# A change to a kernel

A Trainium2 kernel in raw Bass. Each change is traced through the code before it is run; then its result is given, and at the end why.

## The inputs

From the reference program:

~~~python
kernel_name = 'mk_xattn_ffn_d2_seqx_r8_b9f777'
~~~

The reference program's inputs, by name, type and shape:

~~~text
x: float32 [4, 256, 128]
ctx_1024: float32 [4, 256, 128]
L0_xattn_w_cq: float32 [128]
L0_xattn_b_cq: float32 []
L0_xattn_w_c: float32 [128]
L0_xattn_b_c: float32 []
L0_xattn_w_q: float32 [128]
L0_xattn_b_q: float32 []
L0_xattn_W_l: float32 [128, 512]
L0_xattn_b_l: float32 [128]
L0_ffn_Wg: float32 [128, 8]
L0_ffn_W1: float32 [8, 128, 256]
L0_ffn_W2: float32 [8, 128, 256]
L0_ffn_W3: float32 [8, 256, 128]
L1_xattn_W_q: float32 [128, 128]
L1_xattn_W_k: float32 [128, 128]
L1_xattn_W_v: float32 [128, 128]
L1_xattn_W_o: float32 [128, 128]
L1_xattn_b_o: float32 [128]
L1_ffn_kernel: bfloat16 [128, 128]
L1_ffn_input_scale: float32 [1]
L1_ffn_kernel_scale: float32 [1]
L1_ffn_bias: bfloat16 [128]
~~~

## The kernel

This version passes the check below. Parts that the changes do not touch are left out, as marked.

~~~python
import concourse.bass as bass
from concourse import mybir
from contextlib import ExitStack
P = 128
BATCH, SEQ = 4, 256
TOK = BATCH * SEQ
NT = TOK // P
TPB = SEQ // P
HALF = TOK // 2
TPH = NT // 2
E, HID = 8, 256
HB = HID // P
HALVES = ((0, TPH), (TPH, NT))
CHUNKS = ((0, TPH), (TPH, NT - TPB), (NT - TPB, NT))
UNITS = 2 * E
HEADS, HD = 16, 8
HPG = 4
G = HEADS // HPG
QUAD = 32
SHIFT_ROW = 24
WARM_UP = 4
EPS = 1e-5
ATT_SCALE = HD ** -0.5
C_AQ, C_AK, C_ONE, C_IOTA, C_ID = 0, 1, 2, 3, 3 + E
C_ZERO = C_IOTA
N_CONST = C_ID + P
S_WCQ, S_WQ, S_B, S_SIN, S_SK, N_SMALL = 0, 1, 2, 5, 6, 7
def build(nc, x_d, ctx_d, ctxT_d, small_d, wc_d, const_d, wl_d, bl_d, wg_d, w12_d, w3_d,
# ... lines 29 to 32 left out
    ALU = mybir.AluOpType
    ACT = mybir.ActivationFunctionType
    AX = mybir.AxisListType
    stack = ExitStack()
    with stack:
        def sb(name, shape, dt=fp32):
            return stack.enter_context(nc.sbuf_tensor(name, shape, dt))
        def sem(name):
            return stack.enter_context(nc.semaphore(name))
        def plain(ap):
            return ap.bitcast(fp32)
# ... lines 44 to 52 left out
        raw = sb("raw", [P, E * 2 * HID + E * HB * P])
# ... lines 54 to 62 left out
        fb = sb("fb", [P, P], bf16)
        xs = sb("xs", [P, NT, P])
# ... lines 65 to 108 left out
        qs, qa = (keyed[:, (G * HPG + G * n) * SEQ:(G * HPG + G * (n + 1)) * SEQ]
                  .rearrange("p (g q) -> p g q", g=G) for n in range(2))
        N_PROBS = HPG * TPB * SEQ
        probs = raw[:, 0:2 * N_PROBS].rearrange("p (u h k q) -> p u h k q", u=2, h=HPG, k=TPB)
        rest = sb("rest", [P, (4 + G) * SEQ])
        ks = rest[:, 0:2 * SEQ].rearrange("p (u k) -> p u k", u=2)
        hiQ = rest[:, 2 * SEQ:3 * SEQ]
# ... lines 116 to 123 left out
        f16, xq = (cpT[:, n * HALF:(n + 1) * HALF].bitcast(bf16) for n in range(2))
        xqT, fovf = ctxT[:, 0:HALF].bitcast(bf16), ctxT[:, HALF:TOK].bitcast(fp16)
        vflat = vall[:, :, :].rearrange("p t d -> p (t d)")
        yb, yz = (vflat[:, n * HALF:(n + 1) * HALF].bitcast(bf16) for n in range(2))
        fv = ccT
        fe = attT[:, 0:2, :, :].rearrange("p a b c -> p (a b c)")
        fq = attT[:, 2:4, :, :].rearrange("p a b c -> p (a b c)")
# ... lines 131 to 133 left out
        res = cT[:, :].rearrange("p (t d) -> p t d", t=NT)
        lone = {i: stack.enter_context(nc.psum_tensor(f"bank{i}", [P, 512], fp32)) for i in (0, 1, 2, 7)}
        pair = [stack.enter_context(nc.psum_tensor(f"banks{i}{i + 1}", [P, 1024], fp32)) for i in (3, 5)]
# ... lines 137 to 141 left out
        names = """
# ... lines 143 to 147 left out
          route_s uv_ps silu_s hid_s
           y_ps y_w x3T_ps x3T_hi x3T_lo proj_ps q_hi k_hi qs_s ks_s km_act bo_added
          km_pool s1_ps s1_max mT_ps qa_s s2_ps p_s v_s pv_ps o_ev oT_ps den_s ao_s aoT_ps aoT_ev wo_ps x3_s
          rs_s kv_s kovf_s fv_s q_s ovf_s f_s r_s r_pool q_pool nmr_s yz_pool out_pool xq_s fT_ps fT_ev f_ps y_s
          yz_s out_s""".split()
        S = {n: sem(n) for n in names}
        block = stack.enter_context(nc.Block())
        @block.sync
        def _(sp):
            for h in range(2):
                tiles = slice(*HALVES[h])
                sp.dma_start(xs[:, tiles, :], x_d[:, tiles, :]).then_inc(S[f"ld_x{h}"], 16)
            sp.dma_start(ctxT[:, :], ctxT_d).then_inc(S["ld_ctx"], 16)
            sp.dma_start(ctx[:, :, :], ctx_d).then_inc(S["ld_ctx"], 16)
            sp.dma_start(wl[:, :, :], wl_d).then_inc(S["ld_wl"], 16)
            sp.wait_ge(S["ld_x1"], 16)
            sp.wait_ge(S["ld_const"], 16)
            sp.dma_start(w12raw, w12_d).then_inc(S["ld_w12"], 16)
            sp.wait_ge(S["ld_ctx"], 32)
            sp.dma_start(w3raw, w3_d).then_inc(S["ld_w3"], 16)
            sp.wait_ge(S["setup"], 1)
            sp.wait_ge(S["ld_w12"], 16)
            blank = negm[:, :, :, :].rearrange("p u t c -> p (u t c)").unsqueeze(1).broadcast_to([P, 2 * G, HALF])
            sp.dma_start(plain(keyed[:, 0:G * HPG * SEQ]).rearrange("p (n c) -> p n c", n=2 * G), blank)\
                .then_inc(S["km_zero"], 16)
            for c, span in enumerate(CHUNKS):
                if c == 1:
                    sp.wait_ge(S["out_pool"], 1)
                else:
                    sp.wait_ge(S["out_s"], c // 2 + 1)
                sp.dma_start(out_d[:, slice(*span), :], res[:, slice(*span), :]).then_inc(S["stored"], 16)
            sp.wait_ge(S["stored"], 16 * len(CHUNKS))
        @block.gpsimd
        def _(pool):
# ... lines 182 to 185 left out
            pool.memset(vones[:, :, :, HD:HD + 1], 1.0).then_inc(S["setup"], 1)
            def inverse_deviation(n, part, span):
                tiles = slice(*span)
                pool.wait_ge(S["mean_s"], NT * (n - 1) + span[1])
                pool.tensor_scalar(vpe[:, tiles], mv[:, tiles, 1], EPS, None, ALU.add).then_inc(S["var_s"], 1)
                pool.wait_ge(S["var_s"], 2 * (n - 1) + part + 1)
                pool.tensor_tensor(rstd[:, tiles], vpe[:, tiles], expo[:, tiles], ALU.pow).then_inc(S["rstd_s"], 1)
                pool.wait_ge(S["rstd_s"], 2 * (n - 1) + part + 1)
# ... lines 194 to 240 left out
            def masked_keys(m, g, first):
                pool.wait_ge(S["ks_s"], m + 1)
                if not first:
                    pool.wait_ge(S["s2_ps"], 2 * (m - 3))
                for j in range(2, HPG):
                    rows = slice(QUAD * j, QUAD * (j + 1))
                    pool.tensor_tensor(km[rows, g, j, :], ks[rows, g % 2, :],
                                       const[rows, C_ZERO:C_ZERO + 1].broadcast_to([QUAD, SEQ]), ALU.add)\
                        .then_inc(S["km_pool"], 1)
                    pool.wait_ge(S["km_pool"], 2 * m + j - 1)
# ... lines 251 to 278 left out
            cols = slice(0, CHUNKS[0][1] * P)
            pool.wait_ge(S["f_s"], 4)
            pool.tensor_tensor(fq[:, cols], fv[:, cols], fe[:, cols], ALU.add).then_inc(S["r_pool"], 1)
            inverse_deviation(4, 2, CHUNKS[2])
            pool.wait_ge(S["r_pool"], 1)
            pool.tensor_tensor(fq[:, cols], fq[:, cols], fe[:, cols], ALU.subtract).then_inc(S["q_pool"], 1)
            cols, tiles, n = slice(CHUNKS[1][0] * P, CHUNKS[1][1] * P), slice(*CHUNKS[1]), CHUNKS[1][1] - CHUNKS[1][0]
            pool.wait_ge(S["y_s"], 2)
            pool.tensor_tensor(yz[:, cols].rearrange("p (t d) -> p t d", t=n),
                               yb[:, cols].rearrange("p (t d) -> p t d", t=n),
                               fb[:, :].unsqueeze(1).broadcast_to([P, n, P]), ALU.add).then_inc(S["yz_pool"], 1)
            pool.wait_ge(S["yz_pool"], 1)
            pool.tensor_tensor(res[:, tiles, :], xs[:, tiles, :], yz[:, cols].rearrange("p (t d) -> p t d", t=n),
                               ALU.add).then_inc(S["out_pool"], 1)
        @block.scalar
        def _(act):
            act.dma_start(const[:, :], const_d).then_inc(S["ld_const"], 16)
# ... lines 296 to 313 left out
            def w12_hi(*experts):
                act.wait_ge(S["ld_w12"], 16)
                for e in experts:
                    act.copy(w12[:, e, 0, :], w12raw[:, e, :]).then_inc(S["w12_hi"], 1)
            def turned(b):
                act.wait_ge(S["aT_ps"], b + 1)
                act.copy(attT[:, b, :, :], bk[2 + b][:, :]).then_inc(S["aT_ev2"], 1)
            def query_context(h):
                act.wait_ge(S["c2q_ps"], h + 1)
                act.copy(c2qT[:, h * HALF:(h + 1) * HALF], bk[h][:, :]).then_inc(S["c2q_ev"], 1)
# ... lines 324 to 358 left out
            def values_out(h):
                act.wait_ge(S["v_ps"], h + 1)
                act.copy(vall[:, h * TPH:(h + 1) * TPH, :], bk[6 + h][:, :]).then_inc(S["v_ev"], 1)
            def normed_hi(h):
                act.wait_ge(S["xT_ps"], h + 1)
                act.copy(xT[:, 0, h * HALF:(h + 1) * HALF], bk[4 + h][:, :]).then_inc(S["xT_hi"], 1)
# ... lines 365 to 375 left out
            def third_scaled(t):
                act.wait_ge(S["mr3"], t // TPH + 1)
                act.activation(xn[:, t, :], xs[:, t, :], ACT.Identity, scale=rstd[:, t:t + 1],
                               bias=nmr[:, t:t + 1]).then_inc(S["ln3"], 1)
            def logits_out(h):
                act.wait_ge(S["logitT_ps"], h + 1)
                act.copy(logitT[:, h * HALF:(h + 1) * HALF], bk[6][0:E, :]).then_inc(S["logitT_ev"], 1)
            def gap_tanh(h):
                tiles = slice(*HALVES[h])
                act.wait_ge(S["gap_s"], h + 1)
                act.activation(gap[:, 1, tiles], gap[:, 0, tiles], ACT.Tanh, scale=0.5).then_inc(S["gap_tanh"], 1)
            def norm_hi():
                act.wait_ge(S["x3T_ps"], 1)
                act.copy(xT[:, 0, 0:HALF], bk[6][:, :]).then_inc(S["x3T_hi"], 1)
            def later_norm_hi(b):
                act.wait_ge(S["x3T_ps"], b)
                act.copy(xT[:, 0, b * SEQ:(b + 1) * SEQ], bk[7][:, 0:SEQ]).then_inc(S["x3T_hi"], 1)
            def queries_hi(m, bank=0):
                if not (isinstance(m, int) and m == 0):
                    act.wait_ge(S["qs_s"], m)
                act.copy(hiQ.bitcast(r32), bk[bank][:, 0:SEQ]).then_inc(S["q_hi"], 1)
            def keys_hi(m, bank=0):
                if not (isinstance(m, int) and m == 0):
                    act.wait_ge(S["ks_s"], m)
                act.activation(hiK.bitcast(r32), bk[bank][:, SEQ:2 * SEQ], ACT.Identity,
                               bias=const[:, C_ONE:C_ONE + 1]).then_inc(S["k_hi"], 1)
            def proj_hi(m, bank=0):
                act.wait_ge(S["proj_ps"], m + 1)
                queries_hi(m, bank)
                keys_hi(m, bank)
            def masked_keys(m, g, first):
                act.wait_ge(S["ks_s"], m + 1)
                if not first:
                    act.wait_ge(S["s2_ps"], 2 * (m - 3))
                for j in range(2):
                    rows = slice(QUAD * j, QUAD * (j + 1))
                    ins = act.copy(km[rows, g, j, :], ks[rows, g % 2, :])
                ins.then_inc(S["km_act"], 1)
            def exps(m, g, r, first):
                act.wait_ge(S["s2_ps"], 2 * m + r + 1)
                if not first:
                    act.wait_ge(S["pv_ps"], m - 1)
                act.activation(probs[:, g % 2, 2 * r:2 * r + 2, :, :].rearrange("p h k q -> p (h k q)"), pair[r][:, :],
                               ACT.Exp, scale=ATT_SCALE).then_inc(S["p_s"], 1)
            def o_copy(m, g, bank=7):
                act.wait_ge(S["pv_ps"], m + 1)
                act.copy(os_[:, g, :], bk[bank][:, SEQ:2 * SEQ]).then_inc(S["o_ev"], 1)
            def act_batch(b, first, last):
                for g in range(G):
                    m = G * b + g
                    ahead = not (last and g >= 2)
                    if not first or g >= 2:
                        o_copy(m - 2, (g - 2) % G)
                    if ahead:
                        masked_keys(m + 2, (g + 2) % G, first and g < 2)
                    exps(m, g, 0, first and g < 2)
                    if first and g >= 2:
                        later_norm_hi(g)
                    if g == 2 and not first:
                        act.wait_ge(S["aoT_ps"], b)
                        act.copy(aoT[:, :], bk[7][:, 0:SEQ]).then_inc(S["aoT_ev"], 1)
                    if not (last and g >= 1):
                        proj_hi(m + 3)
                    exps(m, g, 1, first and g < 2)
                    if first and g in (1, 2):
                        for t in range(TPB * (g + 1), TPB * (g + 2)):
                            third_scaled(t)
# ... lines 443 to 466 left out
                act_batch(b, False, False)
            act_batch(BATCH - 1, False, True)
            def chunk_norm(c):
                act.wait_ge(S["nmr_s"], c + 1)
                for t in range(*CHUNKS[c]):
                    act.activation(f16[:, t * P:(t + 1) * P], xs[:, t, :], ACT.Identity, scale=rstd[:, t:t + 1],
                                   bias=nmr[:, t:t + 1]).then_inc(S["ln4_act"], 1)
            def chunk_v(c):
                cols = slice(CHUNKS[c][0] * P, CHUNKS[c][1] * P)
                if c < 2:
                    act.wait_ge(S["ln4_act"], CHUNKS[c][1])
                else:
                    act.wait_ge(S["ln4"], TPB)
                act.activation(fv[:, cols], f16[:, cols], ACT.Copy, scale=rs[:, 0:1]).then_inc(S["fv_s"], 1)
            def chunk_overflow(c):
                cols = slice(CHUNKS[c][0] * P, CHUNKS[c][1] * P)
                if c == 0:
                    act.wait_ge(S["q_pool"], 1)
                else:
                    act.wait_ge(S["q_s"], c + 1)
                act.activation(fovf[:, cols], fq[:, cols], ACT.Copy, scale=144.0).then_inc(S["ovf_s"], 1)
            def chunk_turned(c):
                cols = slice(CHUNKS[c][0] * P, CHUNKS[c][1] * P)
                n = (CHUNKS[c][1] - CHUNKS[c][0]) * P // 2
                act.wait_ge(S["fT_ps"], c + 1)
                act.copy(xqT[:, cols], bk[c][:, 0:n].bitcast(bf16)).then_inc(S["fT_ev"], 1)
            def chunk_scaled(c):
                cols = slice(CHUNKS[c][0] * P, CHUNKS[c][1] * P)
                act.wait_ge(S["f_ps"], c + 1)
                act.activation(yb[:, cols], bk[3 + c][:, 0:(CHUNKS[c][1] - CHUNKS[c][0]) * P], ACT.Copy,
                               scale=rs[:, 2:3]).then_inc(S["y_s"], 1)
            for g in range(G - 2, G):
                o_copy(G * (BATCH - 1) + g, g, g - 1)
            chunk_norm(0)
            act.wait_ge(S["aoT_ps"], BATCH)
            act.copy(aoT[:, :], bk[7][:, 0:SEQ]).then_inc(S["aoT_ev"], 1)
            chunk_v(0)
            chunk_norm(1)
            chunk_v(1)
            chunk_v(2)
            for c in range(len(CHUNKS)):
                chunk_overflow(c)
            for c in range(len(CHUNKS)):
                chunk_turned(c)
            for c in range(len(CHUNKS)):
                chunk_scaled(c)
        @block.vector
        def _(dve):
            def moments(n, span, ready):
                if n > 1 and span[0] == 0:
                    dve.wait_ge(S[f"ln{n - 1}"], NT)
                for t in range(*span):
                    ready(t)
                    dve.bn_stats(stats[:, t, :], xs[:, t, :]).then_inc(S["stats_s"], 1)
                for t in range(*span):
                    dve.wait_ge(S["stats_s"], NT * (n - 1) + t + 1)
                    dve.bn_aggr(mv[:, t, :], stats[:, t, :]).then_inc(S["mean_s"], 1)
            def scaled(n, part, span, out=xn):
                dve.wait_ge(S["mean_s"], NT * (n - 1) + span[1])
                dve.wait_ge(S["rstd_s"], 2 * (n - 1) + part + 1)
                for t in range(*span):
                    dve.tensor_scalar(out[:, t, :], xs[:, t, :], mv[:, t, 0:1], rstd[:, t:t + 1],
                                      ALU.subtract, ALU.mult).then_inc(S[f"ln{n}"], 1)
# ... lines 530 to 535 left out
            def keep(h):
                dve.wait_ge(S["cpT_ev"], h + 1)
                dve.tensor_copy(cT[:, h * HALF:(h + 1) * HALF], bk[h][:, :]).then_inc(S["cT_ev2"], 1)
# ... lines 539 to 554 left out
            def turned(b):
                dve.wait_ge(S["aT_ps"], b + 1)
                dve.tensor_copy(attT[:, b, :, :], bk[2 + b][:, :]).then_inc(S["aT_ev"], 1)
# ... lines 558 to 590 left out
            def power_of_two(v, e, scaled_s, count, base):
                dve.wait_ge(S[scaled_s], count)
                dve.tensor_scalar(e.bitcast(i32), v.bitcast(i32), 0x7F800000, None, ALU.bitwise_and)\
                    .then_inc(S["f_s"], 1)
                dve.wait_ge(S["f_s"], base + 1)
                dve.tensor_scalar(e, e, 2.0 ** -6, 1.5 * 2.0 ** 20, ALU.max, ALU.mult).then_inc(S["f_s"], 1)
                dve.wait_ge(S["f_s"], base + 2)
            def round_to_power(v, e, q, base):
                dve.tensor_tensor(q, v, e, ALU.add).then_inc(S["r_s"], 1)
                dve.wait_ge(S["r_s"], base + 1)
                dve.tensor_tensor(q, q, e, ALU.subtract).then_inc(S["q_s"], 1)
            def overflowed(dst, q, ovf, q_s, q_count, ovf_s, count):
                dve.wait_ge(S[q_s], q_count)
                dve.wait_ge(S[ovf_s], count)
                dve.scalar_tensor_tensor(dst, ovf, 0.0, q, ALU.mult, ALU.add).then_inc(S["xq_s"], 1)
# ... lines 606 to 628 left out
            def added_moments(h):
                moments(2, HALVES[h], lambda t: dve.wait_ge(S["z_add"], h + 1))
# ... lines 631 to 699 left out
            def sum_moments(h):
                moments(3, HALVES[h], lambda t: dve.wait_ge(S["y_w"], E * (h + 1)))
# ... lines 702 to 725 left out
            def maxima(m, g, pieces, first):
                for r in pieces:
                    dve.wait_ge(S["s1_ps"], 4 * m + r + 1)
                    if not first:
                        dve.wait_ge(S["mT_ps"], m - 1)
                    c0 = SHIFT_ROW + 2 * QUAD * (r % 2)
                    dve.tensor_reduce(negm[:, g % 2, r // 2, c0:c0 + QUAD + 1:QUAD],
                                      bk[1 + r % 2][:, :].rearrange("p (h k) -> p h k", h=2),
                                      AX.X, ALU.max, negate=True).then_inc(S["s1_max"], 1)
# ... lines 735 to 740 left out
            def normalise(b, t):
                bank = bk[7 * t]
                heads = bank[:, :].rearrange("p (g h r) -> p g h r", g=G, h=HPG)
                dve.wait_ge(S["oT_ps"], 2 * b + t + 1)
                dve.reciprocal(den[:, t, :, :].unsqueeze(3), heads[:, :, :, HD:HD + 1]).then_inc(S["den_s"], 1)
                dve.wait_ge(S["den_s"], 2 * b + t + 1)
                dve.tensor_tensor(ao[:, t, :].rearrange("p (g h d) -> p g h d", g=G, h=HPG),
                                  heads[:, :, :, 0:HD], den[:, t, :, :].unsqueeze(3).broadcast_to([P, G, HPG, HD]),
                                  ALU.mult).then_inc(S["ao_s"], 1)
            def add_attention(b, tiles):
                dve.wait_ge(S["wo_ps"], b + 1)
                dve.wait_ge(S["bo_added"], 2)
                dve.tensor_tensor(xs[:, tiles, :], xs[:, tiles, :],
                                  bk[7][:, 0:SEQ].rearrange("p (t d) -> p t d", t=TPB), ALU.add)\
                    .then_inc(S["x3_s"], 1)
            def dve_batch(b, first, last):
                for g in range(G):
# ... lines 758 to 775 left out
                        maxima(m + 1, (g + 1) % G, (3,), first and g == 0)
                    if g == 1 and not first:
                        normalise(b - 1, 1)
                    if g == 3 and not first:
                        tiles = bass.ds(TPB * (b - 1), TPB) if not last else slice(TPB * (b - 1), TPB * b)
                        add_attention(b - 1, tiles)
            for n in range(UNITS):
# ... lines 783 to 807 left out
            def chunk_out(c):
                cols = slice(CHUNKS[c][0] * P, CHUNKS[c][1] * P)
                tiles = slice(*CHUNKS[c])
                n = CHUNKS[c][1] - CHUNKS[c][0]
                dve.wait_ge(S["y_s"], c + 1)
                dve.tensor_tensor(yz[:, cols].rearrange("p (t d) -> p t d", t=n),
                                  yb[:, cols].rearrange("p (t d) -> p t d", t=n),
                                  fb[:, :].unsqueeze(1).broadcast_to([P, n, P]), ALU.add).then_inc(S["yz_s"], 1)
                dve.wait_ge(S["yz_s"], c // 2 + 1)
                dve.tensor_tensor(res[:, tiles, :], xs[:, tiles, :], yz[:, cols].rearrange("p (t d) -> p t d", t=n),
                                  ALU.add).then_inc(S["out_s"], 1)
            def shift(c):
                tiles = slice(*CHUNKS[c])
                dve.wait_ge(S["rstd_s"], 6 + c + 1)
                dve.scalar_tensor_tensor(nmr[:, tiles], mv[:, tiles, 0], -1.0, rstd[:, tiles], ALU.mult, ALU.mult)\
                    .then_inc(S["nmr_s"], 1)
            def chunk_power(c):
                cols = slice(CHUNKS[c][0] * P, CHUNKS[c][1] * P)
                power_of_two(fv[:, cols], fe[:, cols], "fv_s", c + 1, 2 * (c + 1))
            def chunk_rounded(c):
                cols = slice(CHUNKS[c][0] * P, CHUNKS[c][1] * P)
                round_to_power(fv[:, cols], fe[:, cols], fq[:, cols], c)
            def chunk_overflowed(c):
                cols = slice(CHUNKS[c][0] * P, CHUNKS[c][1] * P)
                q_s, q_count = ("q_pool", 1) if c == 0 else ("q_s", c + 1)
                overflowed(xq[:, cols], fq[:, cols], fovf[:, cols], q_s, q_count, "ovf_s", c + 1)
            for c in range(2):
                moments(4, CHUNKS[c], lambda t: dve.wait_ge(S["x3_s"], t // TPB + 1))
            shift(0)
            for t in range(TPB):
                normalise(BATCH - 1, t)
            shift(1)
            chunk_power(0)
            add_attention(BATCH - 1, slice(NT - TPB, NT))
            moments(4, CHUNKS[2], lambda t: dve.wait_ge(S["x3_s"], BATCH))
            chunk_power(1)
            chunk_rounded(1)
            scaled(4, 2, CHUNKS[2], f16.rearrange("p (t d) -> p t d", t=NT))
            chunk_power(2)
            chunk_rounded(2)
            for c in range(len(CHUNKS)):
                chunk_overflowed(c)
            chunk_out(0)
            chunk_out(2)
        @block.tensor
        def _(pe):
            def three(out, w, x, start, stop):
                pe.matmul(out, w[0], x[0], start=start, stop=False)
                pe.matmul(out, w[0], x[1], start=False, stop=False)
                return pe.matmul(out, w[1], x[0], start=False, stop=stop)
            def turn(ln, out, bank, h):
                for t in range(TPH):
                    pe.wait_ge(S[ln], h * TPH + t + 1)
                    ins = pe.transpose(bk[bank][:, t * P:(t + 1) * P], xn[:, h * TPH + t, :], ident)
                ins.then_inc(S[out], 1)
            def keep_warm(bank, count):
                for _ in range(count):
                    pe.matmul(bk[bank][:, 0:P], ident, ident, start=True, stop=True)
# ... lines 866 to 978 left out
            def up(n, blocks=range(HB)):
                h, e = n // E, n % E
                pe.wait_ge(S["w12_lo"], e + 1)
                cols = slice(h * HALF, (h + 1) * HALF)
                x = (xT[:, 0, cols], xT[:, 1, cols])
                for k in blocks:
                    for w, used in enumerate(("silu_s", "hid_s")):
                        if n > 0:
                            pe.wait_ge(S[used], HB * (n - 1) + k + 1)
                        c0 = w * HID + k * P
                        ins = three(bk[2 * k + w][:, :], (w12[:, e, 0, c0:c0 + P], w12[:, e, 1, c0:c0 + P]),
                                    x, True, True)
                    ins.then_inc(S["uv_ps"], 1)
# ... lines 992 to 1003 left out
            def project(m, g, b, a, late=None, bank=0):
                if a == 0:
                    pe.wait_ge(S["ks_s"], m)
                    pe.wait_ge(S["qs_s"], m)
                if late is not None:
                    pe.wait_ge(S["ao_s"], late)
                cols = slice(b * SEQ, (b + 1) * SEQ) if isinstance(b, int) else bass.ds(SEQ * b, SEQ)
                src = (xT, ctxTs)[a]
                ins = three(bk[bank][:, a * SEQ:(a + 1) * SEQ],
                            (wqk[:, 0, a, g * P:(g + 1) * P], wqk[:, 1, a, g * P:(g + 1) * P]),
                            (src[:, 0, cols], src[:, 1, cols]), True, True)
                if a == 1:
                    ins.then_inc(S["proj_ps"], 1)
            def scores(m, g, r, first):
                pe.wait_ge(S["qs_s"], m + 1)
                if r % 2 == 0:
                    pe.wait_ge(S["km_act"], m + 1)
                else:
                    pe.wait_ge(S["km_pool"], 2 * (m + 1))
                if r == 1 and not first:
                    pe.wait_ge(S["qa_s"], m)
                elif r > 1 or not first:
                    pe.wait_ge(S["s1_max"], 4 * m + r - 1)
                t, pair = r // 2, r % 2
                pe.matmul(bk[1 + r % 2][:, :], qs[:, g, t * P:(t + 1) * P],
                          km[:, g, 2 * pair:2 * pair + 2, :].rearrange("p h k -> p (h k)"),
                          start=True, stop=True).then_inc(S["s1_ps"], 1)
            def turn_maxima(m, g):
                pe.wait_ge(S["s1_max"], 4 * (m + 1))
                for t in range(TPB):
                    ins = pe.transpose(bk[2][:, t * P:(t + 1) * P], negm[:, g % 2, t, :], ident)
                ins.then_inc(S["mT_ps"], 1)
            def shifted_scores(m, g, first):
                pe.wait_ge(S["qa_s"], m + 1)
                for t in range(TPB):
                    for j in range(HPG):
                        if not first and t == 0 and j % 2 == 0:
                            pe.wait_ge(S["p_s"], 2 * (m - 1) + j // 2 + 1)
                        rows = slice(QUAD * j, QUAD * (j + 1))
                        ins = pe.matmul(bk[3 + j][:, t * SEQ:(t + 1) * SEQ], km[rows, g, j, t * P:(t + 1) * P],
                                        qa[rows, g, :], start=True, stop=True, tile_position=(QUAD * j, 0))
                        if t == TPB - 1 and j % 2:
                            ins.then_inc(S["s2_ps"], 1)
            def outputs(m, g, b, first, bank=7):
                pe.wait_ge(S["p_s"], 2 * (m + 1))
                pe.wait_ge(S["v_s"], b + 1)
                if not first and bank == 7:
                    pe.wait_ge(S["o_ev"], m)
                for j in range(HPG):
                    for t in range(TPB):
                        ins = pe.matmul(bk[bank][QUAD * j:QUAD * (j + 1), SEQ:2 * SEQ], vones[:, t, g * HPG + j, :],
                                        probs[:, g % 2, j, t, :], start=t == 0, stop=t == TPB - 1,
                                        tile_position=(0, QUAD * j))
                ins.then_inc(S["pv_ps"], 1)
            def turn_outputs(b, t):
                for g in range(G):
                    ins = pe.transpose(bk[7 * t][:, g * P:(g + 1) * P], os_[:, g, t * P:(t + 1) * P], ident)
                ins.then_inc(S["oT_ps"], 1)
            def turn_normalised(b):
                pe.wait_ge(S["ao_s"], 2 * (b + 1))
                for t in range(TPB):
                    ins = pe.transpose(bk[7][:, t * P:(t + 1) * P], ao[:, t, :], ident)
                ins.then_inc(S["aoT_ps"], 1)
            def output_layer(b):
                pe.wait_ge(S["aoT_ev"], b + 1)
                for t in range(TPB):
                    ins = pe.matmul(bk[7][:, t * P:(t + 1) * P], aoT[:, t * P:(t + 1) * P], wo[:, :],
                                    start=True, stop=True)
                ins.then_inc(S["wo_ps"], 1)
            def pe_batch(b, first, last):
                for g in range(G):
                    m = G * b + g
                    more = not (last and g == G - 1)
                    turn_maxima(m, g)
                    if first and g == 3:
                        pe.wait_ge(S["x3T_lo"], 2)
                    if not first or g >= 2:
                        outputs(m - 2, (g - 2) % G, b if g >= 2 else b - 1, first and g == 2)
                    if more:
                        scores(m + 1, (g + 1) % G, 1, False)
                        scores(m + 1, (g + 1) % G, 2, False)
                    if g == 1 and not first:
                        pe.wait_ge(S["o_ev"], G * b)
                        pe.wait_ge(S["ks_s"], m + 3)
                        turn_outputs(b - 1, 0)
                    shifted_scores(m, g, first and g == 0)
                    if first and g >= 2:
                        pe.wait_ge(S["o_ev"], g - 1)
                        for t in range(TPB):
                            pe.wait_ge(S["ln3"], TPB * g + t + 1)
                            ins = pe.transpose(bk[7][:, t * P:(t + 1) * P], xn[:, TPB * g + t, :], ident)
                        ins.then_inc(S["x3T_ps"], 1)
                    if last and g == G - 1:
                        outputs(m - 1, g - 1, b, False, 1)
                    if more:
                        scores(m + 1, (g + 1) % G, 3, False)
                    if not first:
                        pe.wait_ge(S["o_ev"], m - 1)
                    if g == 1 and not first:
                        turn_outputs(b - 1, 1)
                    if g == 2 and not first:
                        turn_normalised(b - 1)
                    if g == 3 and not first:
                        output_layer(b - 1)
                    if not (last and g >= 1):
                        project(m + 3, (g + 3) % G, b + (g + 3) // G, 0, TPB * b - 1 if g == 1 and not first else None)
                    if not (last and g >= 2):
                        scores(m + 2, (g + 2) % G, 0, False)
                    if not (last and g >= 1):
                        project(m + 3, (g + 3) % G, b + (g + 3) // G, 1)
                    if g == 1 and not first:
                        pe.wait_ge(S["ao_s"], TPB * b)
                    if g == 2 and not first:
                        pe.wait_ge(S["aoT_ev"], b)
                    if g == 3 and not first:
                        pe.wait_ge(S["x3_s"], b)
            pe.wait_ge(S["xT_lo"], 1)
            up(0)
# ... lines 1122 to 1159 left out
            with pe.Fori(1, BATCH - 1) as b:
                pe_batch(b, False, False)
            pe_batch(BATCH - 1, False, True)
            outputs(G * BATCH - 1, G - 1, BATCH - 1, False, 2)
            pe.wait_ge(S["o_ev"], G * BATCH)
            for t in range(TPB):
                turn_outputs(BATCH - 1, t)
            turn_normalised(BATCH - 1)
            output_layer(BATCH - 1)
            pe.wait_ge(S["ident16_s"], 1)
            def chunk_turn(c):
                pe.wait_ge(S["xq_s"], c + 2)
                for t in range(*CHUNKS[c]):
                    c0 = (t - CHUNKS[c][0]) * P // 2
                    ins = pe.transpose(bk[c][:, c0:c0 + P // 2].bitcast(bf16), xq[:, t * P:(t + 1) * P],
                                       ident16[:, :])
                ins.then_inc(S["fT_ps"], 1)
            def chunk_product(c):
                pe.wait_ge(S["fT_ev"], c + 1)
                for t in range(*CHUNKS[c]):
                    c0 = (t - CHUNKS[c][0]) * P
                    ins = pe.matmul(bk[3 + c][:, c0:c0 + P], xqT[:, t * P:(t + 1) * P], kq[:, :],
                                    start=True, stop=True)
                ins.then_inc(S["f_ps"], 1)
            for c in range(len(CHUNKS)):
                chunk_turn(c)
            for c in range(len(CHUNKS)):
                chunk_product(c)
def kernel(**inputs):
    import numpy as np
    import concourse.bacc as bacc
    from concourse import mybir
    from concourse.bass_utils import run_bass_kernel_spmd as run
    a = {k: np.asarray(v) for k, v in inputs.items()}
    def rows(v):
        return np.ascontiguousarray(np.broadcast_to(v.reshape(1, -1), (P, v.size)))
    def tiles(v):
        return np.ascontiguousarray(v.reshape(NT, P, P).transpose(1, 0, 2))
    def stacked(w):
        out = np.zeros((P, G, HPG, 4, HD), w.dtype)
        out[:, :, :, 0:3, :] = w.reshape(P, G, HPG, 1, HD)
        return out.reshape(P, G * P)
    const = np.zeros((P, N_CONST), np.float32)
    row = np.arange(P) % QUAD
    const[:, C_AQ] = -1.0 * (row // HD == 1)
    const[:, C_AK] = -1.0 * (row // HD == 2) + 1.0 * (row == SHIFT_ROW)
    const[:, C_ONE] = row == SHIFT_ROW
    const[:, C_IOTA:C_IOTA + E] = np.arange(E)
    const[:, C_ID:C_ID + P] = np.eye(P)
    small = np.concatenate(
        [a["L0_xattn_w_cq"].reshape(P, 1), a["L0_xattn_w_q"].reshape(P, 1),
         rows(a["L0_xattn_b_cq"]), rows(a["L0_xattn_b_c"]), rows(a["L0_xattn_b_q"]),
         rows(a["L1_ffn_input_scale"]), rows(a["L1_ffn_kernel_scale"])], axis=1)
    arrays = {
        "x": tiles(a["x"]), "ctx": tiles(a["ctx_1024"]), "ctxT": np.ascontiguousarray(a["ctx_1024"].reshape(TOK, P).T),
        "small": small, "wc": rows(a["L0_xattn_w_c"]), "const": const,
        "wl": np.ascontiguousarray(a["L0_xattn_W_l"].T.reshape(4, P, P).transpose(1, 0, 2)),
        "bl": rows(a["L0_xattn_b_l"]), "wg": a["L0_ffn_Wg"],
        "w12": np.ascontiguousarray(np.concatenate([a["L0_ffn_W1"], a["L0_ffn_W2"]], axis=2).transpose(1, 0, 2)),
        "w3": np.ascontiguousarray(a["L0_ffn_W3"].reshape(E, HB, P, P).transpose(2, 0, 1, 3).reshape(P, E, HB * P)),
        "wq": stacked(a["L1_xattn_W_q"]), "wk": stacked(a["L1_xattn_W_k"]), "wv": a["L1_xattn_W_v"],
        "wo": a["L1_xattn_W_o"], "bo": rows(a["L1_xattn_b_o"]), "fk": a["L1_ffn_kernel"], "fb": rows(a["L1_ffn_bias"]),
    }
    nc = bacc.Bacc("TRN2", target_bir_lowering=False, num_devices=1)
    args = [nc.dram_tensor(f"in_{k}", v.shape, mybir.dt.from_np(v.dtype), kind="ExternalInput").ap()
            for k, v in arrays.items()]
    out = nc.dram_tensor("out", (P, NT, P), mybir.dt.float32, kind="ExternalOutput").ap()
    build(nc, *args, out)
    r = run(nc, [{f"in_{k}": np.ascontiguousarray(v) for k, v in arrays.items()}], core_ids=[0])
    return r.results[0]["out"].transpose(1, 0, 2).reshape(BATCH, SEQ, P)
~~~

## The check

Each version is built for the chip and then run in the instruction-level simulator with its race detector on. The run must end, and the outputs must be finite and agree with the reference within bounds. A version can fail by a data race, a semaphore race, a deadlock, NaN or inf, wrong values, a read of memory that it has not written, or a refusal by the build. The simulator fills memory that was never written with NaN and refuses most reads of bytes that still belong to an earlier tile.

## Change 1, to the kernel above

~~~diff
--- before.py
+++ after.py
@@ -12,6 +12,7 @@
 HB = HID // P
 HALVES = ((0, TPH), (TPH, NT))
 CHUNKS = ((0, TPH), (TPH, NT - TPB), (NT - TPB, NT))
+ORDER = (0, 2, 1)
 UNITS = 2 * E
 HEADS, HD = 16, 8
 HPG = 4
@@ -109,7 +110,7 @@
         qs, qa = (keyed[:, (G * HPG + G * n) * SEQ:(G * HPG + G * (n + 1)) * SEQ]
                   .rearrange("p (g q) -> p g q", g=G) for n in range(2))
         N_PROBS = HPG * TPB * SEQ
-        probs = raw[:, 0:2 * N_PROBS].rearrange("p (u h k q) -> p u h k q", u=2, h=HPG, k=TPB)
+        probs = raw[:, 0:3 * N_PROBS].rearrange("p (u h k q) -> p u h k q", u=3, h=HPG, k=TPB)
         rest = sb("rest", [P, (4 + G) * SEQ])
         ks = rest[:, 0:2 * SEQ].rearrange("p (u k) -> p u k", u=2)
         hiQ = rest[:, 2 * SEQ:3 * SEQ]
@@ -148,7 +149,7 @@
           route_s uv_ps silu_s hid_s
            y_ps y_w x3T_ps x3T_hi x3T_lo proj_ps q_hi k_hi qs_s ks_s km_act bo_added
           km_pool s1_ps s1_max mT_ps qa_s s2_ps p_s v_s pv_ps o_ev oT_ps den_s ao_s aoT_ps aoT_ev wo_ps x3_s
-          rs_s kv_s kovf_s fv_s q_s ovf_s f_s r_s r_pool q_pool nmr_s yz_pool out_pool xq_s fT_ps fT_ev f_ps y_s
+          rs_s kv_s kovf_s fv_s q_s ovf_s f_s r_s r_pool nmr_s xq_s fT_ps fT_ev f_ps y_s
           yz_s out_s""".split()
         S = {n: sem(n) for n in names}
         block = stack.enter_context(nc.Block())
@@ -170,12 +171,9 @@
             blank = negm[:, :, :, :].rearrange("p u t c -> p (u t c)").unsqueeze(1).broadcast_to([P, 2 * G, HALF])
             sp.dma_start(plain(keyed[:, 0:G * HPG * SEQ]).rearrange("p (n c) -> p n c", n=2 * G), blank)\
                 .then_inc(S["km_zero"], 16)
-            for c, span in enumerate(CHUNKS):
-                if c == 1:
-                    sp.wait_ge(S["out_pool"], 1)
-                else:
-                    sp.wait_ge(S["out_s"], c // 2 + 1)
-                sp.dma_start(out_d[:, slice(*span), :], res[:, slice(*span), :]).then_inc(S["stored"], 16)
+            for i, c in enumerate(ORDER):
+                sp.wait_ge(S["out_s"], i + 1)
+                sp.dma_start(out_d[:, slice(*CHUNKS[c]), :], res[:, slice(*CHUNKS[c]), :]).then_inc(S["stored"], 16)
             sp.wait_ge(S["stored"], 16 * len(CHUNKS))
         @block.gpsimd
         def _(pool):
@@ -280,16 +278,6 @@
             pool.wait_ge(S["f_s"], 4)
             pool.tensor_tensor(fq[:, cols], fv[:, cols], fe[:, cols], ALU.add).then_inc(S["r_pool"], 1)
             inverse_deviation(4, 2, CHUNKS[2])
-            pool.wait_ge(S["r_pool"], 1)
-            pool.tensor_tensor(fq[:, cols], fq[:, cols], fe[:, cols], ALU.subtract).then_inc(S["q_pool"], 1)
-            cols, tiles, n = slice(CHUNKS[1][0] * P, CHUNKS[1][1] * P), slice(*CHUNKS[1]), CHUNKS[1][1] - CHUNKS[1][0]
-            pool.wait_ge(S["y_s"], 2)
-            pool.tensor_tensor(yz[:, cols].rearrange("p (t d) -> p t d", t=n),
-                               yb[:, cols].rearrange("p (t d) -> p t d", t=n),
-                               fb[:, :].unsqueeze(1).broadcast_to([P, n, P]), ALU.add).then_inc(S["yz_pool"], 1)
-            pool.wait_ge(S["yz_pool"], 1)
-            pool.tensor_tensor(res[:, tiles, :], xs[:, tiles, :], yz[:, cols].rearrange("p (t d) -> p t d", t=n),
-                               ALU.add).then_inc(S["out_pool"], 1)
         @block.scalar
         def _(act):
             act.dma_start(const[:, :], const_d).then_inc(S["ld_const"], 16)
@@ -411,11 +399,13 @@
                     rows = slice(QUAD * j, QUAD * (j + 1))
                     ins = act.copy(km[rows, g, j, :], ks[rows, g % 2, :])
                 ins.then_inc(S["km_act"], 1)
-            def exps(m, g, r, first):
+            def exps(m, g, r, first, slot=None):
                 act.wait_ge(S["s2_ps"], 2 * m + r + 1)
-                if not first:
-                    act.wait_ge(S["pv_ps"], m - 1)
-                act.activation(probs[:, g % 2, 2 * r:2 * r + 2, :, :].rearrange("p h k q -> p (h k q)"), pair[r][:, :],
+                if slot is None:
+                    slot = g % 2
+                    if not first:
+                        act.wait_ge(S["pv_ps"], m - 1)
+                act.activation(probs[:, slot, 2 * r:2 * r + 2, :, :].rearrange("p h k q -> p (h k q)"), pair[r][:, :],
                                ACT.Exp, scale=ATT_SCALE).then_inc(S["p_s"], 1)
             def o_copy(m, g, bank=7):
                 act.wait_ge(S["pv_ps"], m + 1)
@@ -424,11 +414,12 @@
                 for g in range(G):
                     m = G * b + g
                     ahead = not (last and g >= 2)
-                    if not first or g >= 2:
+                    final = last and g == G - 1
+                    if (not first or g >= 2) and not final:
                         o_copy(m - 2, (g - 2) % G)
                     if ahead:
                         masked_keys(m + 2, (g + 2) % G, first and g < 2)
-                    exps(m, g, 0, first and g < 2)
+                    exps(m, g, 0, first and g < 2, 2 if final else None)
                     if first and g >= 2:
                         later_norm_hi(g)
                     if g == 2 and not first:
@@ -436,7 +427,7 @@
                         act.copy(aoT[:, :], bk[7][:, 0:SEQ]).then_inc(S["aoT_ev"], 1)
                     if not (last and g >= 1):
                         proj_hi(m + 3)
-                    exps(m, g, 1, first and g < 2)
+                    exps(m, g, 1, first and g < 2, 2 if final else None)
                     if first and g in (1, 2):
                         for t in range(TPB * (g + 1), TPB * (g + 2)):
                             third_scaled(t)
@@ -467,49 +458,48 @@
                 act_batch(b, False, False)
             act_batch(BATCH - 1, False, True)
             def chunk_norm(c):
-                act.wait_ge(S["nmr_s"], c + 1)
+                act.wait_ge(S["nmr_s"], 1)
                 for t in range(*CHUNKS[c]):
                     act.activation(f16[:, t * P:(t + 1) * P], xs[:, t, :], ACT.Identity, scale=rstd[:, t:t + 1],
                                    bias=nmr[:, t:t + 1]).then_inc(S["ln4_act"], 1)
             def chunk_v(c):
                 cols = slice(CHUNKS[c][0] * P, CHUNKS[c][1] * P)
-                if c < 2:
-                    act.wait_ge(S["ln4_act"], CHUNKS[c][1])
+                if c == 1:
+                    act.wait_ge(S["ln4_act"], TPB)
                 else:
-                    act.wait_ge(S["ln4"], TPB)
+                    act.wait_ge(S["ln4"], TPH + TPB * (c // 2))
                 act.activation(fv[:, cols], f16[:, cols], ACT.Copy, scale=rs[:, 0:1]).then_inc(S["fv_s"], 1)
             def chunk_overflow(c):
                 cols = slice(CHUNKS[c][0] * P, CHUNKS[c][1] * P)
-                if c == 0:
-                    act.wait_ge(S["q_pool"], 1)
-                else:
-                    act.wait_ge(S["q_s"], c + 1)
+                act.wait_ge(S["q_s"], ORDER.index(c) + 2)
                 act.activation(fovf[:, cols], fq[:, cols], ACT.Copy, scale=144.0).then_inc(S["ovf_s"], 1)
             def chunk_turned(c):
                 cols = slice(CHUNKS[c][0] * P, CHUNKS[c][1] * P)
                 n = (CHUNKS[c][1] - CHUNKS[c][0]) * P // 2
-                act.wait_ge(S["fT_ps"], c + 1)
+                act.wait_ge(S["fT_ps"], ORDER.index(c) + 1)
                 act.copy(xqT[:, cols], bk[c][:, 0:n].bitcast(bf16)).then_inc(S["fT_ev"], 1)
             def chunk_scaled(c):
                 cols = slice(CHUNKS[c][0] * P, CHUNKS[c][1] * P)
-                act.wait_ge(S["f_ps"], c + 1)
+                act.wait_ge(S["f_ps"], ORDER.index(c) + 1)
                 act.activation(yb[:, cols], bk[3 + c][:, 0:(CHUNKS[c][1] - CHUNKS[c][0]) * P], ACT.Copy,
                                scale=rs[:, 2:3]).then_inc(S["y_s"], 1)
-            for g in range(G - 2, G):
-                o_copy(G * (BATCH - 1) + g, g, g - 1)
-            chunk_norm(0)
+            for g in range(G - 3, G):
+                o_copy(G * (BATCH - 1) + g, g, (0, 1, 2)[g - 1])
+            chunk_v(0)
+            chunk_norm(1)
             act.wait_ge(S["aoT_ps"], BATCH)
             act.copy(aoT[:, :], bk[7][:, 0:SEQ]).then_inc(S["aoT_ev"], 1)
-            chunk_v(0)
-            chunk_norm(1)
             chunk_v(1)
+            chunk_overflow(0)
             chunk_v(2)
-            for c in range(len(CHUNKS)):
-                chunk_overflow(c)
-            for c in range(len(CHUNKS)):
-                chunk_turned(c)
-            for c in range(len(CHUNKS)):
-                chunk_scaled(c)
+            chunk_overflow(2)
+            chunk_turned(0)
+            chunk_overflow(1)
+            chunk_turned(2)
+            chunk_scaled(0)
+            chunk_scaled(2)
+            chunk_turned(1)
+            chunk_scaled(1)
         @block.vector
         def _(dve):
             def moments(n, span, ready):
@@ -776,6 +766,8 @@
                         maxima(m + 1, (g + 1) % G, (3,), first and g == 0)
                     if g == 1 and not first:
                         normalise(b - 1, 1)
+                    if last and g == 3:
+                        moments(4, CHUNKS[0], lambda t: dve.wait_ge(S["x3_s"], t // TPB + 1))
                     if g == 3 and not first:
                         tiles = bass.ds(TPB * (b - 1), TPB) if not last else slice(TPB * (b - 1), TPB * b)
                         add_attention(b - 1, tiles)
@@ -809,11 +801,11 @@
                 cols = slice(CHUNKS[c][0] * P, CHUNKS[c][1] * P)
                 tiles = slice(*CHUNKS[c])
                 n = CHUNKS[c][1] - CHUNKS[c][0]
-                dve.wait_ge(S["y_s"], c + 1)
+                dve.wait_ge(S["y_s"], ORDER.index(c) + 1)
                 dve.tensor_tensor(yz[:, cols].rearrange("p (t d) -> p t d", t=n),
                                   yb[:, cols].rearrange("p (t d) -> p t d", t=n),
                                   fb[:, :].unsqueeze(1).broadcast_to([P, n, P]), ALU.add).then_inc(S["yz_s"], 1)
-                dve.wait_ge(S["yz_s"], c // 2 + 1)
+                dve.wait_ge(S["yz_s"], ORDER.index(c) + 1)
                 dve.tensor_tensor(res[:, tiles, :], xs[:, tiles, :], yz[:, cols].rearrange("p (t d) -> p t d", t=n),
                                   ALU.add).then_inc(S["out_s"], 1)
             def shift(c):
@@ -826,29 +818,35 @@
                 power_of_two(fv[:, cols], fe[:, cols], "fv_s", c + 1, 2 * (c + 1))
             def chunk_rounded(c):
                 cols = slice(CHUNKS[c][0] * P, CHUNKS[c][1] * P)
-                round_to_power(fv[:, cols], fe[:, cols], fq[:, cols], c)
+                if c == 0:
+                    dve.wait_ge(S["r_pool"], 1)
+                    dve.tensor_tensor(fq[:, cols], fq[:, cols], fe[:, cols], ALU.subtract).then_inc(S["q_s"], 1)
+                else:
+                    round_to_power(fv[:, cols], fe[:, cols], fq[:, cols], ORDER.index(c))
             def chunk_overflowed(c):
                 cols = slice(CHUNKS[c][0] * P, CHUNKS[c][1] * P)
-                q_s, q_count = ("q_pool", 1) if c == 0 else ("q_s", c + 1)
-                overflowed(xq[:, cols], fq[:, cols], fovf[:, cols], q_s, q_count, "ovf_s", c + 1)
-            for c in range(2):
-                moments(4, CHUNKS[c], lambda t: dve.wait_ge(S["x3_s"], t // TPB + 1))
-            shift(0)
+                count = ORDER.index(c) + 1
+                overflowed(xq[:, cols], fq[:, cols], fovf[:, cols], "q_s", count + 1, "ovf_s", count)
+            f16t = f16.rearrange("p (t d) -> p t d", t=NT)
+            moments(4, CHUNKS[1], lambda t: dve.wait_ge(S["x3_s"], t // TPB + 1))
+            scaled(4, 0, CHUNKS[0], f16t)
+            shift(1)
             for t in range(TPB):
                 normalise(BATCH - 1, t)
-            shift(1)
             chunk_power(0)
             add_attention(BATCH - 1, slice(NT - TPB, NT))
             moments(4, CHUNKS[2], lambda t: dve.wait_ge(S["x3_s"], BATCH))
+            chunk_rounded(0)
+            scaled(4, 2, CHUNKS[2], f16t)
             chunk_power(1)
-            chunk_rounded(1)
-            scaled(4, 2, CHUNKS[2], f16.rearrange("p (t d) -> p t d", t=NT))
             chunk_power(2)
             chunk_rounded(2)
-            for c in range(len(CHUNKS)):
-                chunk_overflowed(c)
-            chunk_out(0)
-            chunk_out(2)
+            chunk_overflowed(0)
+            chunk_overflowed(2)
+            chunk_rounded(1)
+            chunk_overflowed(1)
+            for c in ORDER:
+                chunk_out(c)
         @block.tensor
         def _(pe):
             def three(out, w, x, start, stop):
@@ -1044,17 +1042,20 @@
                                         qa[rows, g, :], start=True, stop=True, tile_position=(QUAD * j, 0))
                         if t == TPB - 1 and j % 2:
                             ins.then_inc(S["s2_ps"], 1)
-            def outputs(m, g, b, first, bank=7):
-                pe.wait_ge(S["p_s"], 2 * (m + 1))
+            def outputs(m, g, b, first, bank=7, heads=range(HPG), slot=None):
+                pe.wait_ge(S["p_s"], 2 * m + (heads[-1] // 2 + 1))
                 pe.wait_ge(S["v_s"], b + 1)
                 if not first and bank == 7:
                     pe.wait_ge(S["o_ev"], m)
-                for j in range(HPG):
+                if slot is None:
+                    slot = g % 2
+                for j in heads:
                     for t in range(TPB):
                         ins = pe.matmul(bk[bank][QUAD * j:QUAD * (j + 1), SEQ:2 * SEQ], vones[:, t, g * HPG + j, :],
-                                        probs[:, g % 2, j, t, :], start=t == 0, stop=t == TPB - 1,
+                                        probs[:, slot, j, t, :], start=t == 0, stop=t == TPB - 1,
                                         tile_position=(0, QUAD * j))
-                ins.then_inc(S["pv_ps"], 1)
+                if heads[-1] == HPG - 1:
+                    ins.then_inc(S["pv_ps"], 1)
             def turn_outputs(b, t):
                 for g in range(G):
                     ins = pe.transpose(bk[7 * t][:, g * P:(g + 1) * P], os_[:, g, t * P:(t + 1) * P], ident)
@@ -1077,8 +1078,10 @@
                     turn_maxima(m, g)
                     if first and g == 3:
                         pe.wait_ge(S["x3T_lo"], 2)
+                    final = last and g == G - 1
                     if not first or g >= 2:
-                        outputs(m - 2, (g - 2) % G, b if g >= 2 else b - 1, first and g == 2)
+                        outputs(m - 2, (g - 2) % G, b if g >= 2 else b - 1, first and g == 2,
+                                0 if final else 7, range(2) if final else range(HPG))
                     if more:
                         scores(m + 1, (g + 1) % G, 1, False)
                         scores(m + 1, (g + 1) % G, 2, False)
@@ -1093,11 +1096,11 @@
                             pe.wait_ge(S["ln3"], TPB * g + t + 1)
                             ins = pe.transpose(bk[7][:, t * P:(t + 1) * P], xn[:, TPB * g + t, :], ident)
                         ins.then_inc(S["x3T_ps"], 1)
-                    if last and g == G - 1:
-                        outputs(m - 1, g - 1, b, False, 1)
+                    if final:
+                        outputs(m - 2, g - 2, b, False, 0, range(2, HPG))
                     if more:
                         scores(m + 1, (g + 1) % G, 3, False)
-                    if not first:
+                    if not first and not final:
                         pe.wait_ge(S["o_ev"], m - 1)
                     if g == 1 and not first:
                         turn_outputs(b - 1, 1)
@@ -1105,6 +1108,8 @@
                         turn_normalised(b - 1)
                     if g == 3 and not first:
                         output_layer(b - 1)
+                    if final:
+                        outputs(m - 1, g - 1, b, False, 1)
                     if not (last and g >= 1):
                         project(m + 3, (g + 3) % G, b + (g + 3) // G, 0, TPB * b - 1 if g == 1 and not first else None)
                     if not (last and g >= 2):
@@ -1115,7 +1120,7 @@
                         pe.wait_ge(S["ao_s"], TPB * b)
                     if g == 2 and not first:
                         pe.wait_ge(S["aoT_ev"], b)
-                    if g == 3 and not first:
+                    if g == 3 and not first and not last:
                         pe.wait_ge(S["x3_s"], b)
             pe.wait_ge(S["xT_lo"], 1)
             up(0)
@@ -1160,31 +1165,35 @@
             with pe.Fori(1, BATCH - 1) as b:
                 pe_batch(b, False, False)
             pe_batch(BATCH - 1, False, True)
-            outputs(G * BATCH - 1, G - 1, BATCH - 1, False, 2)
+            outputs(G * BATCH - 1, G - 1, BATCH - 1, False, 2, range(2), 2)
+            outputs(G * BATCH - 1, G - 1, BATCH - 1, False, 2, range(2, HPG), 2)
             pe.wait_ge(S["o_ev"], G * BATCH)
-            for t in range(TPB):
-                turn_outputs(BATCH - 1, t)
+            turn_outputs(BATCH - 1, 0)
+            pe.wait_ge(S["x3_s"], BATCH - 1)
+            turn_outputs(BATCH - 1, 1)
             turn_normalised(BATCH - 1)
             output_layer(BATCH - 1)
             pe.wait_ge(S["ident16_s"], 1)
             def chunk_turn(c):
-                pe.wait_ge(S["xq_s"], c + 2)
+                pe.wait_ge(S["xq_s"], ORDER.index(c) + 2)
                 for t in range(*CHUNKS[c]):
                     c0 = (t - CHUNKS[c][0]) * P // 2
                     ins = pe.transpose(bk[c][:, c0:c0 + P // 2].bitcast(bf16), xq[:, t * P:(t + 1) * P],
                                        ident16[:, :])
                 ins.then_inc(S["fT_ps"], 1)
             def chunk_product(c):
-                pe.wait_ge(S["fT_ev"], c + 1)
+                pe.wait_ge(S["fT_ev"], ORDER.index(c) + 1)
                 for t in range(*CHUNKS[c]):
                     c0 = (t - CHUNKS[c][0]) * P
                     ins = pe.matmul(bk[3 + c][:, c0:c0 + P], xqT[:, t * P:(t + 1) * P], kq[:, :],
                                     start=True, stop=True)
                 ins.then_inc(S["f_ps"], 1)
-            for c in range(len(CHUNKS)):
-                chunk_turn(c)
-            for c in range(len(CHUNKS)):
-                chunk_product(c)
+            chunk_turn(0)
+            chunk_turn(2)
+            chunk_product(0)
+            chunk_product(2)
+            chunk_turn(1)
+            chunk_product(1)
 def kernel(**inputs):
     import numpy as np
     import concourse.bacc as bacc
~~~

### Trace

1. The hunks in order.
- ORDER = (0, 2, 1) is new.
- `probs` grows from 2 to 3 slots of `raw`.
- Semaphores q_pool, yz_pool and out_pool go.
- SP stores chunks in ORDER on out_s.
- Pool loses chunk 0's subtract and chunk 1's output.
- `exps` gets a slot. Unit m=15 uses slot 2 with no pv_ps wait, and its o_copy(13) moves later.
- The ACT tail is reordered: chunk 0's norm leaves ACT, and the counts become ORDER.index.
- DVE takes moments(4, chunk 0) inside the last batch, scaled(4, 0), chunk 0's subtract and chunk 1's output.
- PE `outputs` gets heads and slot. Unit 13 goes to bank 0 in two halves, 14 to bank 1 later, 15 to bank 2 in halves. The wait o_ev (final) goes, the wait x3_s (last) moves, and the tail is reordered.

2. `probs` space. N_PROBS = 4·2·256 = 2048, and three slots are 6144. `raw` has 8·512 + 8·2·128 = 4096 + 2048 = 6144 columns, so slot 2 ends exactly at the edge. Its former content is by size the W3 staging, whose view is in left-out lines. W3 is consumed in the first FFN, long before unit 15's scores. Both exps(15, r) together write all four heads before outputs(15) reads them, so no byte is read unwritten.

3. Can exps(15) run without pv_ps? Slot 2 has no other probs user. PE reads it after `p_s >= 2*m + (heads[-1] // 2 + 1)`: 31 for heads 0,1 and 32 for heads 2,3. exps r=0 writes heads 0,1 and makes p_s 31; r=1 makes it 32. For ordinary calls heads[-1]=3 gives 2m+2, the old count. Unit 14 still waits for pv_ps ≥ 13, which ends the reads of unit 12 in slot 0.

4. Bank 0 for unit 13. Could the second-half columns still be read as key projections? scores(15, r=0) waited for qs_s ≥ 16 and km_act ≥ 16, and the latter follows ks_s ≥ 16. At g=1 of the last batch PE also has `pe.wait_ge(S["ks_s"], m + 3)` = 16. That batch's turn_outputs(2, 0) put the transposes in bank 0. DVE's normalise reads them, and PE waits for ao_s ≥ 6 at the end of g=1. No project runs after g=0. Bank 0 is idle at g=3.

5. The two halves of unit 13 use separate quadrants: rows 0–63 first, 64–127 later, each with start at t=0. By the Trainium skill's PSUM page, start clears bits only in the quadrants written, so neither half disturbs the other's sums. Only the second half increments pv_ps, giving 14. o_copy(13) waits for exactly 14 and reads bank `(0, 1, 2)[0]`.

6. Bank 1 for unit 14: turn_maxima(15) waited for s1_max ≥ 64, so every score bank read has ended. Bank 2 for unit 15: it last held the transposed maxima, and shifted_scores(15) waited for qa_s ≥ 16. These lines order both banks.

7. Bank 7 without the final o_ev wait. Its last outputs unit is 12, at g=2. There PE waits for o_ev ≥ 13, so o_copy(12) has finished; then turn_normalised(2), then aoT_ev ≥ 3. At g=3 output_layer(2) writes the first columns with no reader left. DVE's add_attention(2) reads them. The removed x3_s wait returns as `pe.wait_ge(S["x3_s"], BATCH - 1)` = 3 before turn_outputs(3, 1), the next bank 7 write. turn_outputs(3, 0) writes bank 0 after o_ev ≥ 16, which includes unit 13's copy.

8. Early moments of chunk 0. It waits for ln3 ≥ 8, then x3_s ≥ 1, 1, 2, 2; both counts come from earlier batches' add_attention on DVE. stats and mv rows 0–3 have no layer-3 reader after ln3. mean_s goes 25..28 here, 29..30 for chunk 1, 31..32 for chunk 2: the same order as before. Pool's deviations for parts 0 and 1 are partly left out. The visible counts 7 and 8 fit scaled(4, 0) (rstd_s ≥ 7) and shift(1) (rstd_s ≥ 8).

9. Norm counts. scaled(4, 0) adds 4 to ln4 and scaled(4, 2) adds 2. chunk_v(0) waits 4+2·0 = 4; chunk_v(2) waits 4+2·1 = 6. chunk_norm(1) waits for nmr_s ≥ 1, from the only shift call. chunk_v(1) waits for ln4_act ≥ 2, from two activations. fv_s rises in the order 0, 1, 2, matching chunk_power's c+1.

10. Does chunk 0's normal form change value? DVE computes (x − mean)·rstd where ACT computed x·rstd + nmr: the same quantity, with only rounding apart. Tiles 6 and 7 already took this formula.

11. Quantisation counts. The fixed kernel weight accounts for f_s 2, r_s 1, q_s 1, xq_s 1. chunk_power(0) makes f_s 4, Pool adds, r_pool is 1, DVE subtracts and q_s is 2. Then chunk_rounded(2) has base 1: r_s 2, q_s 3. chunk_rounded(1) has base 2: r_s 3, q_s 4. chunk_overflow waits for 2, 3, 4 in the order 0, 2, 1. overflowed waits for q_s 2, 3, 4 and ovf_s 1, 2, 3. chunk_turn waits for xq_s 2, 3, 4. Every semaphore has one incrementing engine here, so no foreign increment can satisfy a wait.

12. Walk of the tail for a cycle. ACT copies 13, 14, 15; o_ev = 16 frees turn_outputs(3). ACT's chunk_v(0) and chunk_norm(1) need DVE's moments chunk 1, scaled(4, 0) and shift(1), which precede normalise(3). Those need x3_s ≥ 3, from output_layer(2), issued by PE before unit 14. PE gets ao_s ≥ 8, ACT copies aoT, and DVE, after chunk_power(0) (fv_s 1, already issued), adds attention. Then r_pool, q_s 2, rstd_s 9 and ln4 6 follow. ACT's overflow(0) needs q_s 2, chunk_v(2) needs ln4 6; chunk_power(2) then gets fv_s 3. No cycle here.

13. Last stretch: overflow(2) gets q_s 3; DVE overflows 0 and 2; PE turns 0 and 2. ACT does turned(0), overflow(1) at q_s 4, then turned(2). Products 0 and 2 get fT_ev 1 and 2, scaled 0 and 2 get f_ps 1 and 2, and turn(1) gets xq_s 4. turned(1), product(1) and scaled(1) follow at 3. All waits can be met.

14. Banks in that stretch: turns in 0, 1, 2 and products in 3, 4, 5, each bank used once. Banks 3–5 were freed by p_s ≥ 32. Same-engine dependencies on DVE keep their waits: q_s, and yz_s 1, 2, 3 before each residual add.

15. Output: y_s rises for 0, 2, 1, chunk_out waits for 1, 2, 3, and SP waits for out_s 1, 2, 3 and stores the matching spans. `yz`, `fb` and `res` are SBUF operands that DVE already used for the other chunks. No printed line uses a removed semaphore.

16. Weighing: no fault was found. The riskiest accesses are slot 2 of `probs` over old staging, whose readers are unprinted but belong to the first FFN, and bank 0 for unit 13. The second is closed by `pe.wait_ge(S["ao_s"], TPB * b)` together with ks_s ≥ 16. The forecast is a pass.

Verdict before the run: it passes the check (chance of passing: 86 in 100).

### Result

The version passed the check.

## Why change 1 passed

A near version failed with a data race:

~~~text
PsumBankConflict: PSUM bank conflict (core 0): Activation READ(bank7) and the earlier PE WRITE(bank7) both use PSUM bank 3, partitions 0-31, and nothing orders them: the earlier instruction is PE instruction #918 and engine Activation is only synchronized with PE instructions through #916.
Prior Instruction I-3194 :  PE Matmult out=[dt.float32@bank7_set+128:[[512, 128], [1, 128]]] in=[dt.float32@wo_set:[[128, 128], [1, 128]], dt.float32@aoT_set+128:[[256, 128], [1, 128]]] start_tensor_calc=True stop_tensor_calc=True tile_size=(128, 128) tile_position=(0, 0)  update:S[wo_ps]++1
[cut]
~~~

From that version to this one:

~~~diff
--- before.py
+++ after.py
@@ -485,5 +485,5 @@
                                scale=rs[:, 2:3]).then_inc(S["y_s"], 1)
             for g in range(G - 3, G):
-                o_copy(G * (BATCH - 1) + g, g, (7, 1, 2)[g - 1])
+                o_copy(G * (BATCH - 1) + g, g, (0, 1, 2)[g - 1])
             chunk_v(0)
             chunk_norm(1)
@@ -1082,5 +1082,5 @@
                     if not first or g >= 2:
                         outputs(m - 2, (g - 2) % G, b if g >= 2 else b - 1, first and g == 2,
-                                heads=range(2) if final else range(HPG))
+                                0 if final else 7, range(2) if final else range(HPG))
                     if more:
                         scores(m + 1, (g + 1) % G, 1, False)
@@ -1098,5 +1098,5 @@
                         ins.then_inc(S["x3T_ps"], 1)
                     if final:
-                        outputs(m - 2, g - 2, b, False, heads=range(2, HPG))
+                        outputs(m - 2, g - 2, b, False, 0, range(2, HPG))
                     if more:
                         scores(m + 1, (g + 1) % G, 3, False)
~~~

The riskiest spot is unit 13's output in the last batch. This change drops PE's wait before `output_layer(b - 1)`: `if not first and not final:` skips the wait on `o_ev` at g = 3, where it had asked for 14, meaning ACT had copied unit 13. ACT's copy of unit 13 also moves behind the exponentials of unit 15.

The bank keeps this right. `outputs(m - 2, ...)` now gets `0 if final else 7`, its second half gets bank 0, and `o_copy` reads `(0, 1, 2)[g - 1]`. PE writes bank 7 in `output_layer` while ACT reads bank 0.

The near version left unit 13 in bank 7 and read `(7, 1, 2)[g - 1]`. Its message names an ACT read of bank7 against PE #918, a matmul of `wo` with `aoT` that increments `wo_ps`: likely the second matmul of `output_layer(2)`. ACT was synchronized only through #916, which fits the unit 13 matmul that raises `pv_ps` to 14, followed by two output-layer matmuls. The columns differ (256 to 511 read, 128 to 255 written), but the Trainium skill's PSUM page says engines must be ordered by bank and quadrant, not by address, and the message applies the same rule.

Bank 0 is free: PE has waited for `ks_s` 16 and `ao_s` 6. Bank 7's last unit, 12, is covered by `o_ev` 13 at g = 2.

The trace in hindsight. The forecast was right. Steps 4 and 7 decided it: bank 0 is idle after `ao_s` 6 and `ks_s` 16, and bank 7 has no ACT reader left once PE has seen `o_ev` 13 and `aoT_ev` 3. The near version's message confirms that the place named in step 16, unit 13's bank, was the sensitive one. Step 2 identified the old content of slot 2 by its size, 2048 columns, with the readers in left-out lines; step 8 relied on partly unseen Pool counts for `rstd_s`, and step 11 on unseen first counts of the kernel weight. The pass settles these for the simulator; a chip run is not run.

To carry over. When a change drops a wait that let PE reuse a PSUM bank, or delays the copy behind it, list each later PE write to that bank, other columns included, and check that the delayed read is ordered with it or uses another bank.
